# A change to a kernel

A Trainium2 kernel in raw Bass. Each change is traced through the code before it is run; then its result is given, and at the end why.

## The inputs

From the reference program:

~~~python
kernel_name = 'mk_hybrid_d1_jaxref_r4_32e7fc'
~~~

The reference program's inputs, by name, type and shape:

~~~text
L0_attn_a_x: float32 [4, 512, 512]
L0_attn_a_w_in: float32 [6144, 512]
L0_attn_a_w_out: float32 [512, 2048]
L0_attn_b_Wqa: float32 [512, 384]
L0_attn_b_Wqb: float32 [384, 2048]
L0_attn_b_Wkva: float32 [512, 192]
L0_attn_b_Wkvb: float32 [128, 3072]
L0_attn_b_Wo: float32 [2048, 512]
L0_ffn_gate_w: float32 [512, 8]
L0_ffn_w1: float32 [8, 512, 256]
L0_ffn_b1: float32 [8, 256]
L0_ffn_w2: float32 [8, 256, 512]
L0_ffn_b2: float32 [8, 512]
L0_ffn_shared_w1: float32 [512, 512]
L0_ffn_shared_b1: float32 [512]
L0_ffn_shared_w2: float32 [512, 512]
L0_ffn_shared_b2: float32 [512]
~~~

## The kernel

This version passes the check below. Parts that the changes do not touch are left out, as marked.

~~~python
from contextlib import ExitStack
import numpy as np
import concourse.bass as bass
from concourse import mybir
F32 = mybir.dt.float32
F32R = mybir.dt.float32r
BF16 = mybir.dt.bfloat16
I32 = mybir.dt.int32
U32 = mybir.dt.uint32
ALU = mybir.AluOpType
ACT = mybir.ActivationFunctionType
AX = mybir.AxisListType
P = 128
D = 512
KD = D // P
B = 4
S = 512
NT = S // P
H = 16
DH = 128
HALF = 64
QUARTER = 32
KQ = 3
E = 8
SHARED = 2
TOKENS = B * NT
CAP = B * S
TILES = B * S * 2 // P + E - 1
# ... lines 29 to 31 left out
STARTS = [0, 2 * NT, 3 * NT, TOKENS]
GROUPS = len(STARTS) - 1
GT = 2 * NT
WCOLS = 2 * (1024 + 1024)
SLOT = WCOLS + 264
HF = 256
KH = HF // P
# ... lines 39 to 42 left out
HI, LO = 0, 1
# ... lines 44 to 135 left out
def norm_tile_tensor(nc, pe, m, n, r, b, t):
# ... lines 137 to 140 left out
    for k in range(KD):
        last = nc.tensor.transpose(norm_bank(m, r, b, t)[:, k * P:k * P + P],
                                   normal_rows(m, r, b, t)[:, k * P:k * P + P], m.ident[:, :])
    last.then_inc(n.turned, 1)
OPEN = -1
def nothing(*_):
# ... lines 147 to 179 left out
def attend_tensor(nc, pe, m, a, mla, input_ready, first=nothing, after=nothing):
# ... lines 181 to 192 left out
    def turn(u):
        pe.wait_ge(a.probs_ready, NT * (u + 1))
        for group in ((0,), (1,), (3, 2)):
            col = 0
            for j in group:
                for t in range(j, NT):
                    last = nc.tensor.transpose(m.bank[min(j, 2)][:, col:col + P],
# ... lines 200 to 202 left out
    def times_v(u, h, odd, b):
        pe.wait_ge(a.v_lo, u + 1 if mla else pair_values(h, odd, b))
        v_hi, v_lo = values_of(m, odd and not mla, b)
        for j in range(NT):
# ... lines 207 to 210 left out
            last = product(nc, m.bank[5][:, q0:q0 + n], v_hi[:, at], v_lo[:, at],
# ... lines 212 to 221 left out
    def project_q(s, h, odd, b):
# ... lines 223 to 234 left out
        for k in range(kn):
            at = slice(k * DH, k * DH + DH)
            last = product(nc, m.bank[3][:, :], m.w[HI][:, at], m.w[LO][:, at],
                           m.xT[HI][:, b, k, :], m.xT[LO][:, b, k, :], k == 0, k == kn - 1)
        last.then_inc(a.proj_done, 1)
    def project_k(s, h, odd, b):
# ... lines 241 to 248 left out
        if mla:
            last = product(nc, m.bank[4][0:HALF, :], m.w[HI][:, 512:512 + HALF], m.w[LO][:, 512:512 + HALF],
                           m.ckv[HI][:, b, :], m.ckv[LO][:, b, :], True, True)
        else:
            for k in range(KD):
                at = slice(512 + k * DH, 512 + k * DH + DH)
                last = product(nc, m.bank[4][:, :], m.w[HI][:, at], m.w[LO][:, at],
                               m.xT[HI][:, b, k, :], m.xT[LO][:, b, k, :], k == 0, k == KD - 1)
        last.then_inc(a.proj_done, 1)
    def project_v(s, h, b, half):
        pe.wait_ge(a.k_lo if half else a.q_lo, s + 1)
        for i in range(2):
            t = 2 * half + i
            for k in range(KD):
# ... lines 263 to 266 left out
                last = product(nc, m.bank[3 + half][:, i * 2 * DH:(i + 1) * 2 * DH],
# ... lines 268 to 324 left out
def split_weights(nc, act, m, a, mla, h, part, again, free=nothing):
# ... lines 326 to 334 left out
    src, dst = parts[part]
# ... lines 336 to 342 left out
def attend_scalar(nc, act, m, a, mla, free, first=nothing, mid=nothing, after=nothing, prepare=nothing):
# ... lines 344 to 358 left out
        for part in range(2):
# ... lines 360 to 367 left out
        for g, (dst, n, src) in enumerate(((0, 512, 0), (512, 384, 1), (1024, 384, 2))):
            act.wait_ge(a.pt_done, 3 * u + g + 1)
            nc.scalar.activation(m.pt_hi[:, dst:dst + n], m.bank[src][:, 0:n], ACT.Copy).then_inc(a.pt_hi, 1)
    def step(h, odd, b, n1, new=True, mid=None, hook=nothing):
# ... lines 372 to 398 left out
        if new:
            act.wait_ge(a.proj_done, proj * s + 2)
            if mla:
# ... lines 402 to 411 left out
                if b == 0:
                    nc.scalar.activation(m.wo[HI][:, one(h % 2), :], m.bank[3][:, :].rearrange("p (a n) -> p a n", a=1),
                                         ACT.Copy).then_inc(a.wo_hi, 1)
# ... lines 415 to 417 left out
            else:
                nc.scalar.activation(m.k[HI][:, :], m.bank[4][:, :], ACT.Copy).then_inc(a.k_hi, 1)
# ... lines 420 to 423 left out
        if n1:
            act.wait_ge(a.av_done, u + 1)
            ge(act, a.y_done, 4 * u)
            nc.scalar.activation(m.o[HI][:, :], m.bank[5][:, :], ACT.Copy).then_inc(a.o_hi, 1)
        if new and mla:
            nc.scalar.activation(m.v[HI][:, :], m.ctok[:, b, :], ACT.Copy).then_inc(a.v_hi, 1)
        if new and not mla and not odd:
            for half in range(2):
                act.wait_ge(a.v_done, 4 * h + 2 * b + half + 1)
                for other in range(2):
                    nc.scalar.activation(values_part(values_of(m, other, b)[HI], half), values_bank(m, half, other),
                                         ACT.Copy).then_inc(a.v_hi, 1)
# ... lines 436 to 450 left out
def attend_vector(nc, dve, m, a, mla, first=nothing, mid=nothing, after=nothing):
    proj = a.projections
    def mask_and_max(u, b):
        for t in range(NT):
            out, _ = scores_of(m, t)
            n = (t + 1) * P
            nc.vector.tensor_tensor_reduce(
                out=m.s[:, S_AT[t]:S_AT[t] + n], in0=out[:, 0:n], in1=m.mask[:, S - n:S], scale=-SCALE,
                scalar=FLT_MAX, op0=ALU.add, op1=ALU.min, accum_out=m.top[:, b, t:t + 1]).then_inc(a.masked, 1)
    def add_output(v, b, tiles):
        for t in tiles:
            dve.wait_ge(a.y_done, NT * v + t + 1)
            xt = m.x[:, b * NT + t, :]
            nc.vector.scalar_tensor_tensor(out=xt, in0=m.bank[6 + t % 2][:, :], scalar=m.inv[:, b, t:t + 1],
                                           in1=xt, op0=ALU.mult, op1=ALU.add).then_inc(a.y_added, 1)
    def probs_lo(u):
        for g, (dst, n, src) in enumerate(((0, 512, 0), (512, 384, 1), (1024, 384, 2))):
            dve.wait_ge(a.pt_hi, 3 * u + g + 1)
            nc.vector.tensor_tensor(m.pt_lo[:, dst:dst + n], m.bank[src][:, 0:n],
                                    m.pt_hi[:, dst:dst + n].bitcast(F32), ALU.subtract).then_inc(a.pt_lo, 1)
    def rest(out, bank, hi, done):
        return nc.vector.tensor_tensor(out, bank, hi.bitcast(F32), ALU.subtract).then_inc(done, 1)
    def step(h, odd, b, n1, n2, new=True, mid=None, hook=nothing):
        s = 4 * h + b
        u, v, bu, bv = s - 1, s - 2, (b - 1) % B, (b - 2) % B
        if mid:
            dve.wait_ge(a.y_added, NT * (s - 2))
# ... lines 478 to 536 left out
def rest_weights(nc, pool, m, a, mla, h, part):
    pool.wait_ge(a.w_hi, a.parts * h + part + 1)
    src, dst = weight_parts(mla)[part]
    at = slice(dst[0], dst[1])
    raw = m.wo_raw if mla and part == 2 else m.w_raw
    nc.gpsimd.tensor_tensor(m.w[LO][:, at], raw[:, src[0]:src[1]], m.w[HI][:, at].bitcast(F32),
                            ALU.subtract).then_inc(a.w_lo, 1)
def attend_gpsimd(nc, pool, m, a, mla, prepare=nothing):
# ... lines 545 to 547 left out
        for part in range(2):
# ... lines 549 to 556 left out
    def head(h, odd):
# ... lines 558 to 568 left out
        for b in range(B):
# ... lines 570 to 575 left out
            nc.gpsimd.tensor_tensor(m.qf[HALF:P, :], m.ra[HALF:P, :], m.rb[HALF:P, :],
                                    ALU.add).then_inc(a.rope_added, 1)
# ... lines 578 to 596 left out
def attend_sync(nc, sp, m, a, mla, w_dram, wo_dram, wv_dram=None, prepare=nothing, after=nothing):
# ... lines 598 to 628 left out
        for part in blanks:
# ... lines 630 to 637 left out
def prepare_scalar(nc, act, m, small):
    def prepare(h, odd, part):
        act.wait_ge(m.raw_loaded, 8 * twice_piece(h, odd, part) + 16)
        nc.scalar.activation(m.prep_hi_t, m.raw, ACT.Copy).then_inc(m.prep_hi, 2)
        if isinstance(h, int) and h == 0 and part == 1:
            act.wait_ge(small, SMALL)
            nc.scalar.activation(m.gw[:, :, 0:E], m.gw_raw[:, :, :], ACT.Copy).then_inc(m.gw_split, 1)
            nc.scalar.activation(m.b1hi, m.b1raw, ACT.Copy).then_inc(m.b1_split, 1)
    return prepare
def prepare_gpsimd(nc, pool, m, small):
    def prepare(h, odd, part):
        pool.wait_ge(m.prep_hi, twice_piece(h, odd, part) + 2)
        nc.gpsimd.tensor_tensor(m.raw_lo, m.raw, m.prep_hi_t.bitcast(F32), ALU.subtract).then_inc(m.prep_lo, 2)
        if isinstance(h, int) and h == 0 and part == 1:
# ... lines 652 to 656 left out
            nc.gpsimd.tensor_copy(m.meta[:, :, 0], m.table[:, TOKEN]).then_inc(m.gw_split, 1)
            pool.wait_ge(m.b1_split, 1)
            nc.gpsimd.tensor_tensor(m.b1lo, m.b1raw, m.b1hi.bitcast(F32), ALU.subtract).then_inc(m.b1_split, 1)
            nc.gpsimd.tensor_tensor(m.b2raw, m.b2raw, m.b2both, ALU.add).then_inc(m.b1_split, 1)
# ... lines 661 to 675 left out
def latent_tensor(nc, pe, m, l, f, input_ready, first):
    for b in range(B):
        input_ready(b)
        for c in range(KQ + 2):
            if b == 0 and c == 0:
                pe.wait_ge(l.w_in, 32 * 4)
            if b == 0 and c == KQ - 1:
                pe.wait_ge(f.y_added, NT * B * SHARED)
            if b:
                if c <= KQ:
                    pe.wait_ge(l.lo, (KQ + 1) * (b - 1) + c + 1)
                else:
                    pe.wait_ge(l.rope_out, b)
            for k in range(KD):
                at = slice(k * 384 + c * P, k * 384 + c * P + P) if c < KQ else \
                    slice(k * 192 + HALF * (c - KQ), k * 192 + HALF * (c - KQ) + P)
                w = m.w if c < KQ else m.wo1
# ... lines 693 to 712 stand in the diff
        for c in range(KQ + 1):
            out = m.xT[HI][:, b, c, :] if c < KQ else m.ckv[HI][:, b, :]
            nc.scalar.activation(out, m.bank[LATENT_BANK[c]][:, :], ACT.Copy).then_inc(l.hi, 1)
        act.wait_ge(l.tok_done, b + 1)
        if b == 0:
            act.wait_ge(rt.combined, 4 * NT)
# ... lines 719 to 725 stand in the diff
        if b == 0:
            dve.wait_ge(m.rope_loaded, 32)
# ... lines 728 to 734 stand in the diff
        for c in range(KQ + 1):
            dve.wait_ge(l.hi, (KQ + 1) * b + c + 1)
            lo, hi = (m.xT[LO][:, b, c, :], m.xT[HI][:, b, c, :]) if c < KQ else (m.ckv[LO][:, b, :], m.ckv[HI][:, b, :])
# ... lines 738 to 746 stand in the diff
            combined()
        pool.wait_ge(l.rope_out, b + 1)
        if b:
            pool.wait_ge(l.rope_lo, b)
        if b == B - 1:
            pool.wait_ge(a.w_lo, 3)
        nc.gpsimd.tensor_tensor(m.qf[HALF:P, :], m.ra[HALF:P, :], m.rb[HALF:P, :], ALU.add).then_inc(l.rope_added, 1)
        pool.wait_ge(l.rope_hi, b + 1)
        nc.gpsimd.tensor_tensor(m.xT[LO][HALF:P, b, KQ, :], m.qf[HALF:P, :],
                                m.xT[HI][HALF:P, b, KQ, :].bitcast(F32), ALU.subtract).then_inc(l.rope_lo, 1)
    pool.wait_ge(l.rope_lo, B)
READ = 2
# ... lines 759 to 768 left out
def chained(dve, sem, count):
    def then(op):
# ... lines 771 to 778 left out
def pick_vector(nc, dve, m, g, L, q):
    count = [CHAIN * (GROUPS * L + q)]
    then = chained(dve, g.chain, count)
# ... lines 782 to 784 left out
        then(nc.vector.tensor_reduce(top, logits, axis=AX.X, op=ALU.max))
        then(nc.vector.tensor_tensor(pick, logits, wide(top), ALU.is_equal))
        then(nc.vector.tensor_tensor(pick, pick, across(m.table[:, RAMP], n), ALU.mult))
        then(nc.vector.tensor_reduce(rank, pick, axis=AX.X, op=ALU.max))
        then(nc.vector.tensor_tensor(pick, pick, wide(rank), ALU.is_equal))
    dve.wait_ge(g.logits_done, B * L + STARTS[q + 1] // NT)
    bank, first = (7, 256) if q == 0 else (4, (q - 1) * NT * 2 * E)
# ... lines 792 to 797 left out
    then(nc.vector.scalar_tensor_tensor(out=logits, in0=pick1, scalar=-FLT_MAX,
                                        in1=logits, op0=ALU.mult, op1=ALU.add))
# ... lines 800 to 802 left out
def place_vector(nc, dve, m, g, L, q):
    count = [CHAIN * (GROUPS * L + q) + PICKED]
    then = chained(dve, g.chain, count)
# ... lines 806 to 817 left out
def gate_vector(nc, dve, m, g, L):
    count = [4 * L]
    then = chained(dve, g.gated, count)
# ... lines 821 to 828 left out
COUNT = slice(2 * E + 16, 2 * E + 16 + TILES)
# ... lines 830 to 834 left out
def tables_vector(nc, dve, m, rt, L):
    count = [TABLES * L]
    then = chained(dve, rt.tabled, count)
    total, need, incl, mask, over = m.totals[:, :], m.need[:, 4:4 + E], m.need[:, 12:12 + E], m.mask40, m.sorts
    then(nc.vector.tensor_tensor(total, m.base[:, GROUPS - 1, :], m.table[:, REGION], ALU.subtract))
    steps = m.table[:, STEPS16].rearrange("p (a j) -> p a j", a=1).to_broadcast([P, E, 16])
    then(nc.vector.tensor_tensor(m.over16[:, :, :], wide(total, 16), steps, ALU.is_gt))
    then(nc.vector.tensor_reduce(need, m.over16[:, :, :], axis=AX.X, op=ALU.add))
    then(nc.vector.tensor_tensor(m.scan[:, 0, 4:4 + E], need, m.need[:, 3:3 + E], ALU.add))
    then(nc.vector.tensor_tensor(m.scan[:, 1, 4:4 + E], m.scan[:, 0, 4:4 + E], m.scan[:, 0, 2:2 + E], ALU.add))
    then(nc.vector.tensor_tensor(incl, m.scan[:, 1, 4:4 + E], m.scan[:, 1, 0:E], ALU.add))
    tiles = m.table[:, COUNT].rearrange("p (i a) -> p i a", a=1).to_broadcast([P, TILES, E - 1])
    ends = m.need[:, 12:12 + E - 1].rearrange("p (a e) -> p a e", a=1).to_broadcast([P, TILES, E - 1])
    needs = m.need[:, 4:4 + E - 1].rearrange("p (a e) -> p a e", a=1).to_broadcast([P, TILES, E - 1])
    then(nc.vector.tensor_tensor(mask, ends, tiles, ALU.is_le))
    then(nc.vector.tensor_reduce(over[:, 0, :], mask, axis=AX.X, op=ALU.add))
    then(nc.vector.tensor_tensor(mask, mask, needs, ALU.mult))
    then(nc.vector.tensor_reduce(over[:, 1, :], mask, axis=AX.X, op=ALU.add))
    then(nc.vector.tensor_tensor(over[:, 1, :], m.table[:, COUNT], over[:, 1, :], ALU.subtract))
    then(nc.vector.scalar_tensor_tensor(out=over[:, 1, :], in0=over[:, 0, :], scalar=float(CAP // P),
                                        in1=over[:, 1, :], op0=ALU.mult, op1=ALU.add))
    nc.vector.tensor_copy(m.tab[:, E_AT:E_AT + 2 * TILES],
                          over.rearrange("p a n -> p (a n)")).then_inc(rt.tables_out, 1)
    nc.vector.tensor_copy(m.tab[:, END_AT:END_AT + E], incl).then_inc(rt.tables_out, 1)
    nc.vector.tensor_scalar(m.esc[:, :], over[:, 0, :], -1.0, float(E), ALU.mult, ALU.add).then_inc(rt.tables_out, 1)
    assert count[0] == TABLES * (L + 1)
TABLES = 12
TABLES_OUT = 3
Y_BANK = [2, 5, 6, 7]
HQ_SLOT = [0, 1, 0, 1, 0, 0, 1, 0]
HQ_BEFORE = [None, None, 0, 1, 2, 4, 3, 5]
T_BANK = [3, 4]
H_BANK = [2, 7]
OUT_BANK = [5, 6]
RING = 6
# ... lines 870 to 874 left out
def ffn_tensor(nc, pe, m, n, f, g, rt, a, L, tail=nothing):
    r, s0 = 2 * L + 1, 2 * B * L
    i0 = TILES * L
    def up(v, b, j):
# ... lines 879 to 881 left out
        for k in range(KD):
# ... lines 883 to 887 left out
            last = product(nc, m.bank[j][:, :], w[HI][:, at], w[LO][:, at],
                           m.xT[HI][:, b, k, :], m.xT[LO][:, b, k, :], k == 0, k == KD - 1)
        last.then_inc(f.up_done, 1)
    def down(v, tiles, placed=0):
        s = s0 + v
        if tiles[0] == 0:
            pe.wait_ge(f.h_lo, KH * (s + 1))
# ... lines 895 to 899 left out
        for t in tiles:
# ... lines 901 to 903 left out
            for k in range(KH):
                at = slice(t * P, t * P + P)
                last = product(nc, m.bank[Y_BANK[t]][:, :], m.hq[HI][:, HQ_SLOT[v], k, at], m.hq[LO][:, HQ_SLOT[v], k, at],
                               w[HI][:, k, :], w[LO][:, k, :], k == 0, k == KH - 1)
            last.then_inc(f.y_done, 1)
# ... lines 909 to 912 left out
    def logits(b):
        ge(pe, g.lt_out, B * L + b)
        for k in range(KD):
            for part in (HI, LO):
                last = nc.tensor.matmul(m.bank[3][0:2 * E, :], m.gw[:, k, :], m.xT[part][:, b, k, :],
                                        start=k == 0 and part == HI, stop=k == KD - 1 and part == LO)
        last.then_inc(g.lt_done, 1)
    def turn_logits(b):
        pe.wait_ge(g.lt_out, B * L + b + 1)
        for t in range(NT):
            col = t * 2 * E
            last = nc.tensor.transpose(turned_logits(m, b)[:, col:col + 2 * E], m.lt[b % 2][:, t * P:t * P + P],
                                       m.ident[0:2 * E, 0:2 * E])
# ... lines 926 to 931 stand in the diff
        for j in range(1, n + 1):
            last = nc.tensor.matmul(m.bank[7][:, j * E:n * E + E], m.ones16[:, :],
                                    picked[:, 0:n + 1 - j, :].rearrange("p n e -> p (n e)"),
                                    start=False, stop=j == n)
        last.then_inc(g.rank_done, 1)
    def turn(i):
# ... lines 938 to 941 left out
        for k in range(KD):
            last = nc.tensor.transpose(m.bank[T_BANK[i % 2]][:, k * P:k * P + P], m.xs[i % RING][:, k * P:k * P + P],
                                       m.ident[:, :])
        last.then_inc(rt.turned, 1)
    def route_up(i, slot):
        pe.wait_ge(rt.xs_lo, i0 + i + 1)
        ge(pe, rt.gelu_done, i0 + i - 1)
        if i < 2:
            pe.wait_ge(f.gelu_done, KH * (s0 + B + 1))
# ... lines 951 to 955 left out
        nc.tensor.matmul(out, m.ones[0:2, :], slot[0:2, WCOLS:WCOLS + HF], start=False, stop=True).then_inc(rt.up_done, 1)
    def shared_added(bank):
        pe.wait_ge(f.y_added, NT * (s0 + B) + Y_BANK.index(bank) + 1)
    def turn_hidden(i):
# ... lines 960 to 963 left out
        for k in range(KH):
            last = nc.tensor.transpose(m.bank[H_BANK[i % 2]][:, k * P:k * P + P], m.hs[:, i % 2, k * P:k * P + P],
                                       m.ident[:, :])
        last.then_inc(rt.h_turned, 1)
    def route_down(i, slot):
# ... lines 969 to 972 left out
        for k in range(KH):
# ... lines 974 to 976 left out
            last = product(nc, m.bank[OUT_BANK[i % 2]][:, :], m.hT[HI][:, i % 2, at], m.hT[LO][:, i % 2, at],
                           w, wl, k == 0, k == KH - 1)
        last.then_inc(rt.y_done, 1)
# ... lines 980 to 984 left out
    pe.wait_ge(a.y_added, NT * B * H)
# ... lines 986 to 1001 left out
    pe.wait_ge(f.gelu_done, KH * (s0 + 2))
# ... lines 1003 to 1005 left out
    norm_tile(3, 2)
    norm_tile(3, 3)
# ... lines 1008 to 1017 stand in the diff
    rank(2)
    up(3, 3, 1)
# ... lines 1020 to 1027 left out
    before = None
# ... lines 1029 to 1040 left out
        before = slot
# ... lines 1042 to 1045 left out
    up(B + 2, 2, 1)
    pe.wait_ge(rt.y_out, i0 + TILES)
    down(B + 1, (0, 1, 2, 3))
# ... lines 1049 to 1056 stand in the diff
    def hidden(v, j):
        s, slot = s0 + v, HQ_SLOT[v]
        act.wait_ge(f.up_done, KH * s + j + 1)
        ge(act, f.h_lo, KH * s - KH + j + 1)
# ... lines 1061 to 1064 left out
        act.wait_ge(f.gelu_done, KH * s + j + 1)
        if j == 0 and HQ_BEFORE[v] is not None:
            act.wait_ge(f.y_done, NT * (s0 + HQ_BEFORE[v] + 1))
# ... lines 1068 to 1070 left out
        nc.scalar.activation(m.hq[HI][:, slot, j, :], m.hid[:, j, :], ACT.Copy).then_inc(f.h_hi, 1)
    def norm_tile(b, t):
        norm_tile_scalar(nc, act, m, n, r, b, t)
    def logits(b):
        act.wait_ge(g.lt_done, B * L + b + 1)
        ge(act, g.logits_done, B * L + b - 1)
        nc.scalar.activation(m.lt[b % 2], m.bank[3][0:2 * E, :], ACT.Copy).then_inc(g.lt_out, 1)
    def tag(q):
        act.wait_ge(g.chain, CHAIN * (GROUPS * L + q) + RANKED)
        n, at = group(q)
        first = STARTS[q] % GT
        nc.scalar.activation(m.rows[q > 0][:, first:first + n, D:ROW], m.meta[:, at, :], ACT.Copy).then_inc(g.tagged, 1)
    def input_hi(i):
        act.wait_ge(rt.turned, i0 + i + 1)
        ge(act, rt.up_done, i0 + i - 1)
        nc.scalar.activation(m.xsT[HI][i % 2], m.bank[T_BANK[i % 2]][:, :], ACT.Copy).then_inc(rt.xs_hi, 1)
# ... lines 1087 to 1091 left out
    def gelu(i):
        act.wait_ge(rt.up_done, i0 + i + 1)
        ge(act, rt.h_turned, i0 + i - 1)
        nc.scalar.activation(m.hs[:, i % 2, :], m.bank[i % 2][:, 0:HF], ACT.Gelu).then_inc(rt.gelu_done, 1)
    def hidden_hi(i):
        act.wait_ge(rt.h_turned, i0 + i + 1)
        ge(act, rt.y_done, i0 + i - 1)
        nc.scalar.activation(m.hT[HI][:, i % 2, :], m.bank[H_BANK[i % 2]][:, 0:HF], ACT.Copy).then_inc(rt.h_hi, 1)
# ... lines 1100 to 1106 left out
    act.wait_ge(a.y_done, NT * B * H)
# ... lines 1108 to 1127 left out
    act.wait_ge(f.h_lo, KH * (s0 + B + 1))
    act.wait_ge(f.y_done, NT * (s0 + B))
# ... lines 1130 to 1133 left out
    for i in range(TILES):
# ... lines 1135 to 1139 left out
        if i == 3:
            act.wait_ge(g.gated, 4 * L + 1)
            nc.scalar.activation(m.gap_exp[:, :], m.gap[:, :], ACT.Exp).then_inc(g.exp_done, 1)
        hidden_hi(i)
    for v in range(B + 1, 2 * B):
# ... lines 1145 to 1150 stand in the diff
    i0 = TILES * L
    def rest(v, j):
        slot = HQ_SLOT[v]
        dve.wait_ge(f.h_hi, KH * (s0 + v) + j + 1)
        nc.vector.tensor_tensor(m.hq[LO][:, slot, j, :], m.hid[:, j, :], m.hq[HI][:, slot, j, :].bitcast(F32),
                                ALU.subtract).then_inc(f.h_lo, 1)
    def add(v, tiles=range(NT)):
        b = v % B
        if v < B and b < 2:
            dve.wait_ge(rt.restaged, GT * L + NT * (b + 1))
        for t in tiles:
            dve.wait_ge(f.y_done, NT * (s0 + v) + t + 1)
            xt = m.x[:, b * NT + t, :]
            nc.vector.tensor_tensor(xt, m.bank[Y_BANK[t]][:, :], xt, ALU.add).then_inc(f.y_added, 1)
# ... lines 1165 to 1170 left out
    def mark(i):
        rows = m.xs[i % RING]
# ... lines 1173 to 1175 left out
        nc.vector.scalar_tensor_tensor(out=m.ids[:, i % IDS:i % IDS + 1], in0=m.first[:, i % 2:i % 2 + 1],
                                       scalar=rows[:, D:D + 1], in1=m.table[:, PADS.start + i:PADS.start + i + 1],
                                       op0=ALU.add, op1=ALU.min).then_inc(rt.marked, 1)
# ... lines 1179 to 1182 left out
    def output(i):
        expert = dve.value_load(m.tab[0:1, E_AT + i:E_AT + i + 1], min_val=0, max_val=E - 1)
        dve.wait_ge(rt.y_done, i0 + i + 1)
        if i >= Y_RING:
            dve.wait_ge(rt.y_stored[i % Y_RING], ring_count(Y_RING, L, i - Y_RING))
        nc.vector.tensor_tensor(m.yb[i % Y_RING], m.bank[OUT_BANK[i % 2]][:, :],
                                m.b2[:, bass.ds(expert % 2, 1), :].rearrange("p a n -> p (a n)"),
                                ALU.add).then_inc(rt.y_out, 1)
# ... lines 1191 to 1209 left out
    add(0)
    norm_tile(3, 0)
    norm_tile(3, 1)
    add(1, (0, 1))
# ... lines 1214 to 1216 left out
    add(1, (2, 3))
    place_vector(nc, dve, m, g, L, 1)
    rest(2, 0)
# ... lines 1220 to 1231 stand in the diff
    mark(0)
    input_lo(1)
    mark(1)
    add(B, (0, 1))
    for i in range(TILES):
# ... lines 1237 to 1241 left out
        else:
            add(B, (2, 3))
# ... lines 1244 to 1249 left out
    rest(B + 2, 0)
    rest(B + 2, 1)
    add(B + 1)
# ... lines 1253 to 1263 stand in the diff
        i = NT * b + t
        c = TOKENS * L + i
        xt = m.x[:, i, :]
# ... lines 1267 to 1274 stand in the diff
def ffn_gpsimd(nc, pool, m, n, f, g, rt, a, L, xs_d, ys_d):
    r = 2 * L + 1
    i0 = TILES * L
    def restage(i):
# ... lines 1279 to 1281 left out
        nc.gpsimd.tensor_scalar(m.rows[0][:, i, 0:D], m.x[:, i, :], m.moments[:, b, t, 0:1], m.rstd[:, b, t:t + 1],
                                ALU.subtract, ALU.mult).then_inc(rt.restaged, 1)
    def scatter(i):
# ... lines 1285 to 1291 left out
        for k in range(2):
            nc.gpsimd.indirect_dma_start(xs_d, bass.IndirectOffsetOnAxis(ap=m.pos[:, k, i:i + 1], axis=0),
                                         m.rows[half][:, i % GT, :], None).then_inc(rt.scattered[half], 16)
    def scatter_out(i):
        pool.wait_ge(rt.marked, 2 * (i0 + i + 1))
        pool.wait_ge(rt.y_out, i0 + i + 1)
        nc.gpsimd.indirect_dma_start(ys_d, bass.IndirectOffsetOnAxis(ap=m.ids[:, i % IDS:i % IDS + 1], axis=0),
# ... lines 1299 to 1301 left out
        restage(i)
    pool.wait_ge(m.filled, 32 * PIECES)
    for i in range(TOKENS):
# ... lines 1305 to 1310 stand in the diff
def load_split(sp, ws, piece, at, dst, sem):
    for part in (HI, LO):
        src = ws[piece, :, 1024 * part + at.start:1024 * part + at.stop]
        sp.dma_start(dst[part].bitcast(F32), src).then_inc(sem, 16)
def ffn_sync(nc, sp, m, n, f, g, rt, a, L, ws, bi, bs, xs_d, ys_d, between=nothing, after=nothing):
    r, s0, i0 = 2 * L + 1, 2 * B * L, TILES * L
    whole = slice(0, 1024)
    def load_slot(e):
        s = e % 2
        sp.dma_start(m.slots[:, s, 0:WCOLS].bitcast(F32).rearrange("p (a n) -> p a n", a=2),
                     ws[2 * e:2 * e + 2, :, :].rearrange("a p n -> p a n")).then_inc(rt.w_ready, 16)
# ... lines 1322 to 1330 stand in the diff
    sp.wait_ge(a.wo_lo, H)
    load_split(sp, ws, 2 * E + 3, whole, [t[:, :] for t in m.wob_flat], f.w2b_in)
    sp.wait_ge(a.proj_done, a.projections * B * H)
    load_split(sp, ws, 2 * E, whole, [t[:, 0:1024] for t in m.w], f.w1_in)
    sp.wait_ge(a.y_done, NT * B * H)
# ... lines 1336 to 1345 left out
    for i in range(RING):
        if i == 2:
            sp.wait_ge(f.up_done, KH * (s0 + B + 1))
# ... lines 1349 to 1353 left out
    sp.wait_ge(f.y_done, NT * (s0 + B))
    between()
    for e in range(2, E):
        end = sp.value_load(m.tab[0:1, END_AT + e - 2:END_AT + e - 1], min_val=1, max_val=TILES)
        sp.wait_ge(rt.w_ready, 48 * (E * L + e))
        sp.wait_ge(rt.y_out, end + i0)
# ... lines 1360 to 1371 stand in the diff
        self.moments_done = sem("moments_done")
        self.var_done = sem("var_done")
        self.root_done = sem("root_done")
# ... lines 1375 to 1379 left out
class AttendSems:
    def __init__(self, sem, mla):
# ... lines 1382 to 1404 left out
        self.y_done = sem("y_done")
        self.y_added = sem("y_added")
        self.projections = 2
        self.parts = 3 if mla else 2
        if mla:
            self.combined = sem("combined")
# ... lines 1411 to 1418 left out
class LatentSems:
    def __init__(self, sem):
# ... lines 1421 to 1430 left out
        self.rope_lo = sem("rope_lo")
class GateSems:
    def __init__(self, sem):
# ... lines 1434 to 1440 left out
        self.gated = sem("gated")
        self.exp_done = sem("exp_done")
class RouteSems:
    def __init__(self, sem):
# ... lines 1445 to 1454 left out
        self.up_done = sem("up_done")
        self.gelu_done = sem("gelu_done")
        self.h_turned = sem("h_turned")
        self.h_hi = sem("h_hi")
        self.h_lo = sem("h_lo")
# ... lines 1460 to 1465 stand in the diff
    def __init__(self, sem):
        self.w1_in = sem("w1_in")
# ... lines 1468 to 1470 left out
        self.up_done = sem("up_done")
# ... lines 1472 to 1474 left out
        self.y_done = sem("y_done")
        self.y_added = sem("y_added")
class Buffers:
    pass
def program(nc, x_in, wa, wva, woa, wb, wob, rope, gate, b1, wr, b1r, b2r, b2s, table, out):
    with ExitStack() as ctx:
# ... lines 1481 to 1489 left out
        def full(name, of, cols, dt=F32):
            return nc.alloc_sbuf_tensor_at(name, [P, cols.stop - cols.start], dt, offset=places[of] + 4 * cols.start)
# ... lines 1492 to 1520 left out
        m.var, m.root, m.rstd0, m.rstd = (sb(n, [P, B, NT]) for n in ("var", "root", "rstd0", "rstd"))
# ... lines 1522 to 1542 left out
        doubles = [full(f"row_{name}", name, slice(0, 2 * ROW))[:, :] for name in ("pt_hi", "pt_lo")]
        m.rows = [full(f"rows{i}", "arena", slice(i * SLOT, i * SLOT + GT * ROW))[:, :].rearrange("p (t n) -> p t n", t=GT)
                  for i in range(2)]
        m.meta = sb("meta", [P, TOKENS, ROW - D])
        m.xs = singles + [t[:, k * ROW:(k + 1) * ROW] for t in doubles for k in range(2)]
        m.yb = [full("yb0", "hq_hi", slice(1536, 2048))[:, :], full("yb1", "hq_lo", slice(1536, 2048))[:, :], m.w_raw[:, 1024:1536]]
        flat = [t[:, :, :, :].rearrange("p a k n -> p (a k n)") for t in m.hq]
        turned = full("xs_turned", "xn", slice(0, 1024), F32R)
        m.xsT = [[turned[:, 0:512], turned[:, 512:1024]], [t[:, 1024:1536] for t in m.w]]
        m.wob_flat = [full("w2b_hi", "wo_raw", slice(0, 1024), F32R), full("w2b_lo", "w_raw", slice(0, 1024), F32R)]
# ... lines 1553 to 1568 stand in the diff
        m.logits, m.pick1, m.pick2, m.place = (spare[0][:, 64 * i:64 * i + 64].rearrange("p (n e) -> p n e", e=E) for i in range(4))
        m.over16 = sb("over16", [P, E, 16])
        m.mask40 = spare[1][:, 0:TILES * (E - 1)].rearrange("p (i e) -> p i e", e=E - 1)
        m.sorts = spare[1][:, 274:274 + 2 * TILES].rearrange("p (a i) -> p a i", a=2)
        m.table = sb("table", [P, TABLE])
        m.base, m.totals, m.need, m.scan = sb("base", [P, GROUPS, E]), sb("totals", [P, E]), sb("need", [P, 20]), sb("scan", [P, 2, 12])
        m.posf, m.pos, m.g12 = sb("posf", [P, 2, GT]), sb("pos", [P, 2, TOKENS], U32), sb("g12", [P, 2, TOKENS])
        m.tab = sb("tab", [P, 2 * TILES + E], I32)
        m.top1, m.top2, m.gap, m.gap_exp = (sb(n, [P, TOKENS]) for n in ("top1", "top2", "gap", "gap_exp"))
        m.rank = sb("rank", [P, GT])
        m.esc, m.first, m.ids = sb("esc", [P, TILES]), sb("first", [P, 2]), sb("ids", [P, IDS], U32)
# ... lines 1580 to 1593 left out
        ws, bi, bs, ys_d = (nc.dram_tensor(n, shape, F32, kind="Internal").ap() for n, shape in (
# ... lines 1595 to 1597 left out
        a1, a2 = AttendSems(named("attn"), False), AttendSems(named("mla"), True)
        lat = LatentSems(named("latent"))
        g = GateSems(named("gate"))
        f, rt = ExpertSems(named("expert")), RouteSems(named("route"))
        block = ctx.enter_context(nc.Block())
        @block.sync
        def _(sp):
# ... lines 1605 to 1615 left out
            sp.dma_start(m.table[:, :], table).then_inc(small_loaded, 16)
# ... lines 1617 to 1625 left out
            def load_wkva():
                first = slice(512, 1024)
# ... lines 1628 to 1634 left out
            sp.wait_ge(rt.combined, 4 * NT)
# ... lines 1636 to 1640 left out
            for b in range(B - 1):
                sp.wait_ge(rt.combined, 2 * (TOKENS + NT * (b + 1)))
                sp.dma_start(out[b, :, :].rearrange("(t p) d -> p t d", p=P),
                             m.x[:, b * NT:(b + 1) * NT, :]).then_inc(stored, 16)
            for t in range(NT):
                sp.wait_ge(rt.combined, 2 * (TOKENS + NT * (B - 1) + t + 1))
# ... lines 1647 to 1649 left out
        def _(pool):
# ... lines 1651 to 1654 left out
            nc.gpsimd.tensor_copy(m.blank[:, D:D + 2], m.table[:, PAD]).then_inc(m.zeros_set, 2)
            attend_gpsimd(nc, pool, m, a1, False, prepare_gpsimd(nc, pool, m, small_loaded))
            ffn_gpsimd(nc, pool, m, n, f, g, rt, a1, 0, xs_d[0], ys_d)
            def last_combined():
                pool.wait_ge(rt.combined, 2 * TOKENS)
# ... lines 1660 to 1666 stand in the diff
            pool.wait_ge(a2.v_lo, B * H)
            ffn_gpsimd(nc, pool, m, n, f, g, rt, a2, 1, xs_d[1], ys_d)
        places = {(1, i): (0, i) for i in range(NT)}
# ... lines 1670 to 1672 left out
        def woven(r, stats, start, tile):
            def first(b, i):
                if r == 0:
                    if b == 0 and i == OPEN:
                        stats(1)
                        start(1)
                elif i == OPEN and b < B - 1:
                    stats(b + 1)
                    start(b + 1)
                for (batch, t), place in (later if r else places).items():
                    if place == (b, i):
                        tile(batch, t)
                        if t == NT - 1 and r == 0 and batch < B - 1:
                            start(batch + 1)
                if r == 0 and (b, i) in ((0, 2), (1, OPEN)):
                    stats(b + 2)
            return first
        @block.scalar
        def _(act):
            def root(r):
                return lambda b: norm_root_scalar(nc, act, m, n, r, b)
            def tile(r):
                return lambda b, t: norm_tile_scalar(nc, act, m, n, r, b, t)
            def tiles(r):
                return lambda b: [tile(r)(b, t) for t in range(NT)]
            root(0)(0)
            tiles(0)(0)
# ... lines 1700 to 1706 stand in the diff
            ffn_scalar(nc, act, m, n, f, g, rt, a2, 1, xs_d[1])
        @block.vector
        def _(dve):
# ... lines 1710 to 1722 left out
            def tile(r):
                return lambda b, t: norm_tile_vector(nc, dve, m, n, r, b, t)
            def tiles(r):
                def after(b):
                    for t in range(NT):
                        tile(r)(b, t)
                return after
            both(0)(0)
            tiles(0)(0)
            dve.wait_ge(m.const_set, CONSTS)
# ... lines 1733 to 1747 stand in the diff
                return lambda b, t: norm_tile_tensor(nc, pe, m, n, r, b, t)
            def ready(r):
                return lambda b: pe.wait_ge(n.xt_lo, NT * (B * r + b + 1))
            def ready_and_banks(b):
                ready(0)(b if b < 2 else B - 1)
            def behind(r, bank_free):
                def after(i):
                    if i == 0:
                        bank_free()
                    for t in range(NT):
                        tile(r)(i, t)
                return after
            def latents_ready(b):
                last = b if b == 0 else B - 1
                pe.wait_ge(lat.lo, (KQ + 1) * (last + 1))
                pe.wait_ge(lat.rope_lo, last + 1)
# ... lines 1764 to 1766 left out
            def a2_banks():
                pe.wait_ge(a2.nope_out, B * H)
                pe.wait_ge(a2.rope_out, B * H)
                pe.wait_ge(a2.k_lo, B * H)
# ... lines 1771 to 1779 left out
def kernel(**inputs):
# ... lines 1781 to 1784 left out
    def tiles(w, cols):
# ... lines 1786 to 1801 left out
    def down_rows(w):
        return w.reshape(-1, KH, P, D).transpose(0, 2, 1, 3).reshape(-1, P, KH * D)
    b1 = sb1.reshape(SHARED, KH, P).transpose(2, 0, 1)
    shared = np.stack([up_rows(sw1.reshape(D, 2, HF).transpose(1, 0, 2)), down_rows(sw2.reshape(2, HF, D))], axis=1).reshape(2 * SHARED, P, 1024)
    experts = np.stack([up_rows(arr("L0_ffn_w1")), down_rows(arr("L0_ffn_w2"))], axis=1).reshape(2 * E, P, 1024)
    latent = np.concatenate([tiles(arr("L0_attn_b_Wqa"), 384).reshape(P, -1), tiles(wkva, 192).reshape(P, -1),
                             np.zeros((P, 1792), np.float32)], axis=1)
    wr = np.concatenate([experts, shared, latent.reshape(P, 4, 1024).transpose(1, 0, 2)])
# ... lines 1810 to 1816 stand in the diff
    freqs = inv_freq[:, None] * np.arange(S, dtype=np.float32)[None, :]
    rope = np.stack([np.concatenate([np.cos(freqs), np.cos(freqs)]), np.concatenate([np.sin(freqs), -np.sin(freqs)])]).astype(np.float32)
    arrays = {
        "x_in": c(arr("L0_attn_a_x")), "wa": c(wqk), "wva": c(wv), "woa": c(wo_a),
        "wb": c(wb), "wob": c(wob), "rope": c(rope), "gate": c(tiles(arr("L0_ffn_gate_w"), E)),
        "b1": c(b1), "wr": c(wr), "b1r": c(arr("L0_ffn_b1")), "b2r": c(arr("L0_ffn_b2")),
        "b2s": c(b2s), "table": c(table),
# ... lines 1824 to 1830 left out
~~~

## The check

Each version is built for the chip and then run in the instruction-level simulator with its race detector on. The run must end, and the outputs must be finite and agree with the reference within bounds. A version can fail by a data race, a semaphore race, a deadlock, NaN or inf, wrong values, a read of memory that it has not written, or a refusal by the build. The simulator fills memory that was never written with NaN and refuses most reads of bytes that still belong to an earlier tile. The race detector takes semaphore waits and drains, with what follows from them, as order. Queue order serves between TensorE's matmuls and transposes, except in the row-tile case below; on another engine it does not order a compute instruction's write after an earlier compute instruction's read, whatever the distance. It also counts as data races, when nothing orders them, two engines on one PSUM bank and 32-partition quadrant, reads included; two matmuls from different row tiles of one tiling mode into one bank and quadrant; and two Pool instructions in which different Q7 cores both read or both write the same 16 partitions, the cores being counted from each operand's start partition. A wait on an engine's compute instruction covers its earlier compute instructions. Most reads of SBUF or PSUM bytes last written under another tensor's name are refused, padding included.

## Change 1, to the kernel above

~~~diff
--- before.py
+++ after.py
@@ -693,20 +693,20 @@
                 last = product(nc, m.bank[LATENT_BANK[c]][:, :], w[HI][:, at], w[LO][:, at],
                                m.xT[HI][:, b, k, :], m.xT[LO][:, b, k, :], k == 0, k == KD - 1)
             last.then_inc(l.done, 1)
-            if 0 < c <= KQ:
+            if c:
                 first(b, c - 1)
         pe.wait_ge(l.ckv_out, b + 1)
         ge(pe, l.tok_out, b)
         for t in range(NT):
             last = nc.tensor.transpose(m.bank[7][:, t * P:t * P + P], m.ckv32[:, t * P:t * P + P], m.ident[:, :])
         last.then_inc(l.tok_done, 1)
-        first(b, NT - 1)
 def latent_scalar(nc, act, m, l, rt, first, then):
     for b in range(B):
         for i in range(OPEN, NT - 1):
             first(b, i)
         act.wait_ge(l.done, (KQ + 2) * b + KQ + 1)
         nc.scalar.activation(m.ckv32[:, :], m.bank[5][:, :], ACT.Copy).then_inc(l.ckv_out, 1)
+        first(b, NT - 1)
         act.wait_ge(l.done, (KQ + 2) * (b + 1))
         if b == B - 1:
             then()
@@ -719,7 +719,6 @@
         nc.scalar.activation(m.ctok[:, b, :], m.bank[7][:, :], ACT.Copy).then_inc(l.tok_out, 1)
         act.wait_ge(l.rope_added, b + 1)
         nc.scalar.activation(m.xT[HI][HALF:P, b, KQ, :], m.qf[HALF:P, :], ACT.Copy).then_inc(l.rope_hi, 1)
-        first(b, NT - 1)
 def latent_vector(nc, dve, m, l, first):
     def rotary(b):
         dve.wait_ge(l.done, (KQ + 2) * (b + 1))
@@ -728,7 +727,7 @@
         ge(dve, l.rope_added, b)
         rotate(nc, m, m.bank[6]).then_inc(l.rope_out, 1)
     for b in range(B):
-        for i in range(OPEN, NT - 1):
+        for i in range(OPEN, NT):
             first(b, i)
         if b == B - 1:
             rotary(b)
@@ -738,9 +737,12 @@
             nc.vector.tensor_tensor(lo, m.bank[LATENT_BANK[c]][:, :], hi.bitcast(F32), ALU.subtract).then_inc(l.lo, 1)
         if b < B - 1:
             rotary(b)
-        first(b, NT - 1)
-def latent_gpsimd(nc, pool, m, l, a, then, combined):
+def latent_gpsimd(nc, pool, m, l, a, sum_up, then, combined):
     for b in range(B):
+        if b + 2 < B:
+            if b:
+                pool.wait_ge(l.rope_lo, b)
+            sum_up(b + 2)
         if b == B - 1:
             pool.wait_ge(l.rope_lo, b)
             then()
@@ -926,6 +928,8 @@
         last.then_inc(g.logits_done, 1)
     def rank(q):
         pe.wait_ge(g.chain, CHAIN * (GROUPS * L + q) + PICKED)
+        if q == 1:
+            pe.wait_ge(f.y_added, NT * (s0 + 2))
         n, picked = group(q)[0], m.picked[q > 0]
         nc.tensor.matmul(m.bank[7][:, 0:(n + 1) * E], m.tri16[:, :], picked[:, :, :].rearrange("p n e -> p (n e)"),
                          start=True, stop=False)
@@ -1008,10 +1012,9 @@
     down(1, (2, 3))
     ready(3)
     logits(3)
-    pe.wait_ge(f.y_added, NT * (s0 + 2))
-    rank(1)
     up(2, 2, 0)
     turn_logits(3)
+    rank(1)
     up(2, 2, 1)
     up(3, 3, 0)
     pe.wait_ge(g.placed, GROUPS * L + 2)
@@ -1049,8 +1052,8 @@
     up(B + 3, 3, 0)
     up(B + 3, 3, 1)
     down(B + 2, (0, 1, 2, 3))
+    tail(0)
     down(B + 3, (0, 1, 2, 3))
-    tail(0)
 def ffn_scalar(nc, act, m, n, f, g, rt, a, L, xs_d, root=nothing, tail=nothing):
     r, s0 = 2 * L + 1, 2 * B * L
     i0 = TILES * L
@@ -1145,6 +1148,8 @@
         hidden(v, 0)
         hidden(v, 1)
     root(0)
+    for b in range(1, B if L else 2):
+        scale_scalar(nc, act, m, rt, g, L, b)
     tail(0)
 def ffn_vector(nc, dve, m, n, f, g, rt, a, L, stats=nothing, start=nothing, tail=nothing):
     r, s0 = 2 * L + 1, 2 * B * L
@@ -1220,12 +1225,12 @@
     pick_vector(nc, dve, m, g, L, 2)
     rest(2, 1)
     place_vector(nc, dve, m, g, L, 2)
+    tables_vector(nc, dve, m, rt, L)
     rest(3, 0)
     rest(3, 1)
     add(2)
     rest(B, 0)
     rest(B, 1)
-    tables_vector(nc, dve, m, rt, L)
     add(3)
     dve.wait_ge(rt.tables_out, TABLES_OUT * (L + 1))
     input_lo(0)
@@ -1253,11 +1258,16 @@
     combine_vector(nc, dve, m, rt, L, 0)
     rest(B + 3, 0)
     rest(B + 3, 1)
-    add(B + 2)
     stats(0)
     start(0)
+    add(B + 2)
     tail(0)
+    if L:
+        gather_vector(nc, dve, m, f, rt, L, 1)
+        gather_vector(nc, dve, m, f, rt, L, 2)
     add(B + 3)
+    if L:
+        gather_vector(nc, dve, m, f, rt, L, 3)
 def combine_vector(nc, dve, m, rt, L, b):
     dve.wait_ge(rt.ys_in[b], YS_LOADS[b] * (L + 1))
     for t in range(NT):
@@ -1267,8 +1277,30 @@
         for k in range(2):
             if k:
                 dve.wait_ge(rt.combined, 2 * c + 1)
-            nc.vector.scalar_tensor_tensor(out=xt, in0=m.ys[b][k][t], scalar=m.g12[:, k, i:i + 1],
+            nc.vector.scalar_tensor_tensor(out=xt, in0=m.ys[L][b][k][t], scalar=m.g12[:, k, i:i + 1],
                                            in1=xt, op0=ALU.mult, op1=ALU.add).then_inc(rt.combined, 1)
+    dve.wait_ge(rt.combined, 2 * (TOKENS * L + NT * (b + 1)))
+def scale_scalar(nc, act, m, rt, g, L, b):
+    act.wait_ge(g.gated, 4 * (L + 1))
+    act.wait_ge(rt.ys_in[b], YS_LOADS[b] * (L + 1))
+    for t in range(NT):
+        i = NT * b + t
+        for k in range(2):
+            y = m.ys[L][b][k][t]
+            nc.scalar.activation(y, y, ACT.Copy, scale=m.g12[:, k, i:i + 1]).then_inc(rt.scaled, 1)
+def sum_gpsimd(nc, pool, m, rt, L, b):
+    for t in range(NT):
+        c = (TOKENS - NT) * L + NT * (b - 1) + t
+        pool.wait_ge(rt.scaled, 2 * c + 2)
+        first, second = (m.ys[L][b][k][t] for k in range(2))
+        nc.gpsimd.tensor_tensor(first, first, second, ALU.add).then_inc(rt.summed, 1)
+    pool.wait_ge(rt.summed, (TOKENS - NT) * L + NT * b)
+def gather_vector(nc, dve, m, f, rt, L, b):
+    dve.wait_ge(f.y_added, NT * (2 * B * L + B + b + 1))
+    for t in range(NT):
+        dve.wait_ge(rt.summed, (TOKENS - NT) * L + NT * (b - 1) + t + 1)
+        xt = m.x[:, NT * b + t, :]
+        nc.vector.tensor_tensor(xt, m.ys[L][b][0][t], xt, ALU.add).then_inc(rt.combined, 2)
     dve.wait_ge(rt.combined, 2 * (TOKENS * L + NT * (b + 1)))
 YS_LOADS = [32, 32, 128, 32]
 IDS = 8
@@ -1305,6 +1337,8 @@
         scatter(i)
     for i in range(TILES):
         scatter_out(i)
+    for b in range(1, B if L else 2):
+        sum_gpsimd(nc, pool, m, rt, L, b)
 def load_rows(eng, m, rt, xs_d, i, block):
     rows = xs_d.rearrange("(r p) d -> r p d", p=P)[bass.ds(block, 1), :, :].rearrange("r p d -> p (r d)")
     eng.dma_start(m.xs[i % RING], rows).then_inc(rt.xs_loaded[i % RING], 16)
@@ -1322,9 +1356,9 @@
         sp.dma_start(m.slots[0:2, s, WCOLS:WCOLS + HF].bitcast(F32), bi[e, :, :]).then_inc(rt.w_ready, 16)
         sp.dma_start(m.b2[:, s, :], bs[e:e + 1, :].to_broadcast([P, D])).then_inc(rt.w_ready, 16)
     def load_output(b):
-        rows = ys_d[0:2 * B * S, :].rearrange("(k b t p) d -> k b p t d", k=2, b=B, t=NT)
+        rows = ys_d[0:2 * B * S, :].rearrange("(k b p t) d -> k b p t d", k=2, b=B, t=NT)
         for k in range(2):
-            for dst, tiles in m.ys_parts[b][k]:
+            for dst, tiles in m.ys_parts[L][b][k]:
                 sp.dma_start(dst, rows[k, b, :, tiles, :]).then_inc(rt.ys_in[b], 16)
     sp.wait_ge(m.prep_stored, 32 * PIECES)
     sp.wait_ge(a.w_lo, a.parts * H)
@@ -1360,12 +1394,13 @@
         load_slot(e)
     for i in range(TILES - Y_RING, TILES):
         sp.wait_ge(rt.y_stored[i % Y_RING], ring_count(Y_RING, L, i))
-    for b in range(B - 1):
+    for b in range(B if L else B - 1):
         load_output(b)
-    sp.wait_ge(f.up_done, KH * (s0 + 2 * B))
-    after()
-    sp.wait_ge(f.y_done, NT * (s0 + 2 * B))
-    load_output(B - 1)
+    if L == 0:
+        sp.wait_ge(f.up_done, KH * (s0 + 2 * B))
+        after()
+        sp.wait_ge(f.y_done, NT * (s0 + 2 * B))
+        load_output(B - 1)
 class NormSems:
     def __init__(self, sem):
         self.stats_done = sem("stats_done")
@@ -1460,6 +1495,8 @@
         self.y_done = sem("y_done")
         self.y_out = sem("y_out")
         self.y_stored = [sem(f"y_stored{i}") for i in range(Y_RING)]
+        self.scaled = sem("scaled")
+        self.summed = sem("summed")
         self.ys_in = [sem(f"ys_in{b}") for b in range(B)]
         self.combined = sem("combined")
 class ExpertSems:
@@ -1553,16 +1590,17 @@
         m.wob = [t[:, :].rearrange("p (k n) -> p k n", k=KH) for t in m.wob_flat]
         arrived = [full(f"arrived{i}", "arena", slice(i * SLOT, i * SLOT + 4096))[:, :].rearrange("p (k t n) -> p k t n", k=2, t=NT)
                    for i in range(2)]
-        late = [full(f"arrived_{name}", name, slice(0, 2048))[:, :].rearrange("p (t n) -> p t n", t=NT) for name in ("hq_hi", "hq_lo")]
+        late = [[full(f"arrived_{name}", name, slice(0, 2048))[:, :].rearrange("p (t n) -> p t n", t=NT) for name in names]
+                for names in (("hq_hi", "hq_lo"), ("xT_hi", "xT_lo"))]
         def parts_of(k):
             return [(doubles[k][:, 0:D].rearrange("p (t n) -> p t n", t=1), slice(0, 1)),
                     (doubles[k][:, ROW:ROW + D].rearrange("p (t n) -> p t n", t=1), slice(1, 2)),
                     (singles[k][:, 0:D].rearrange("p (t n) -> p t n", t=1), slice(2, 3)),
                     (m.b2[:, k:k + 1, :], slice(3, 4))]
-        m.ys_parts = [[[(t[:, k, :, :], slice(0, NT))] for k in range(2)] for t in arrived]
-        m.ys_parts += [[parts_of(k) for k in range(2)], [[(late[k], slice(0, NT))] for k in range(2)]]
-        m.ys = [[[dst[:, t, :] for dst, tiles in m.ys_parts[b][k] for t in range(tiles.stop - tiles.start)]
-                 for k in range(2)] for b in range(B)]
+        m.ys_parts = [[[[(t[:, k, :, :], slice(0, NT))] for k in range(2)] for t in arrived]
+                      + [[parts_of(k) for k in range(2)], [[(last[k], slice(0, NT))] for k in range(2)]] for last in late]
+        m.ys = [[[[dst[:, t, :] for dst, tiles in m.ys_parts[L][b][k] for t in range(tiles.stop - tiles.start)]
+                  for k in range(2)] for b in range(B)] for L in range(2)]
         m.hT = [t[:, 1024:1536].rearrange("p (a n) -> p a n", a=2) for t in flat]
         m.hs = m.s[:, 0:512].rearrange("p (a n) -> p a n", a=2)
         spare = [full(f"spare_{n}", n, slice(2 * ROW, PT_COLS))[:, :] for n in ("pt_hi", "pt_lo")]
@@ -1660,7 +1698,7 @@
                 nc.gpsimd.memset(m.pt_hi[:, PT_ZERO:PT_ZERO + P].bitcast(F32), 0.0).then_inc(m.rezeroed, 1)
                 nc.gpsimd.memset(m.pt_lo[:, PT_ZERO:PT_ZERO + P].bitcast(F32), 0.0).then_inc(m.rezeroed, 1)
                 pool.wait_ge(m.rezeroed, 2)
-            latent_gpsimd(nc, pool, m, lat, a2, lambda: [rest_weights(nc, pool, m, a2, True, 0, part) for part in range(3)],
+            latent_gpsimd(nc, pool, m, lat, a2, lambda b: sum_gpsimd(nc, pool, m, rt, 0, b), lambda: [rest_weights(nc, pool, m, a2, True, 0, part) for part in range(3)],
                           last_combined)
             attend_gpsimd(nc, pool, m, a2, True)
             pool.wait_ge(a2.q_lo, B * H)
@@ -1700,7 +1738,11 @@
             attend_scalar(nc, act, m, a1, False, nothing, woven(0, root(0), nothing, tile(0)), root(1), tiles(1),
                           prepare_scalar(nc, act, m, small_loaded))
             ffn_scalar(nc, act, m, n, f, g, rt, a1, 0, xs_d[0], root(2), tiles(2))
-            latent_scalar(nc, act, m, lat, rt, woven(2, root(2), nothing, tile(2)),
+            def root_and_scale(b):
+                root(2)(b)
+                if b + 1 < B:
+                    scale_scalar(nc, act, m, rt, g, 0, b + 1)
+            latent_scalar(nc, act, m, lat, rt, woven(2, root_and_scale, nothing, tile(2)),
                           lambda: [split_weights(nc, act, m, a2, True, 0, part, False) for part in range(3)])
             attend_scalar(nc, act, m, a2, True, lambda i: act.wait_ge(lat.done, (KQ + 2) * B), nothing, root(3),
                           tiles(3))
@@ -1733,15 +1775,13 @@
             attend_vector(nc, dve, m, a1, False, woven(0, stats(0), start(0), tile(0)), both(1), tiles(1))
             dve.wait_ge(small_loaded, SMALL)
             def finished(b):
-                combine_vector(nc, dve, m, rt, 0, b)
+                gather_vector(nc, dve, m, f, rt, 0, b)
                 stats(2)(b)
             ffn_vector(nc, dve, m, n, f, g, rt, a1, 0, stats(2), start(2), tiles(2))
             latent_vector(nc, dve, m, lat, woven(2, finished, start(2), tile(2)))
             dve.wait_ge(lat.rope_added, B)
             attend_vector(nc, dve, m, a2, True, nothing, both(3), tiles(3))
             ffn_vector(nc, dve, m, n, f, g, rt, a2, 1)
-            for b in range(1, B):
-                combine_vector(nc, dve, m, rt, 1, b)
         @block.tensor
         def _(pe):
             def tile(r):
@@ -1810,7 +1850,7 @@
     b2s = np.broadcast_to(arr("L0_ffn_shared_b2"), (E, D))
     lane = np.arange(P)[:, None]
     table = np.concatenate([E - np.arange(E), CAP * np.arange(E), [-1], P * np.arange(1, 16), np.arange(TILES)])
-    table = np.concatenate([np.broadcast_to(table, (P, table.size)), B * S + P * np.arange(TOKENS)[None] + lane,
+    table = np.concatenate([np.broadcast_to(table, (P, table.size)), B * S + S * (np.arange(TOKENS)[None] // NT) + NT * lane + np.arange(TOKENS)[None] % NT,
                             np.full((P, 1), 1 << 20), np.full((P, 1), -1),
                             2 * B * S + P * np.arange(TILES)[None] + lane], axis=1).astype(np.float32)
     inv_freq = (1.0 / np.float32(10000.0) ** (np.arange(QUARTER, dtype=np.float32) * np.float32(2.0 / HALF))).astype(np.float32)
~~~

### Trace

1. The diff, in order.
- latent_tensor, latent_scalar, latent_vector: `first(b, 3)` moves earlier in batch b (after c=4 on PE, after `ckv_out` on ACT, before the `l.lo` work on DVE).
- latent_gpsimd: `sum_up(b + 2)` for b=0,1.
- rank: the `f.y_added` wait moves inside. rank(1) now follows `up(2, 2, 0)` and `turn_logits(3)`.
- ffn_tensor: `tail(0)` precedes `down(B + 3)`.
- ffn_scalar, ffn_gpsimd, ffn_vector: scale, sum and gather replace most of combine. tables_vector runs earlier, add(B+2) runs after stats and start.
- ys_d row order (k b p t), with the matching table column.
- ffn_sync: for L=1 all outputs load without the up_done/y_done waits.
- New semaphores `scaled`, `summed`. `m.ys` and `m.ys_parts` are indexed by L, and for L=1 batch 3 lands in xT_hi/xT_lo.
- The main program passes the new callbacks.

2. Does the new row order agree on both sides? The table gives B*S + S*(n//4) + 4*lane + n%4. For n=0, lane 0 this is 2048; for n=5, lane 2 it is 2048+512+8+1; for n=15, lane 127 it is 2048+1536+508+3 = 4095. The map is one to one on 2048..4095. The load reads `(k b p t)`, so batch 1, p=2, t=1 is row 512+9 of its k half. The values agree, and the broadcast shape is still [128,16].

3. `scaled` and `summed` counts. For L=0, ffn_scalar scales b=1. woven calls `root_and_scale(b + 1)`: b=0 gives root(1), scale(2); b=1 gives root(2), scale(3); b=2 gives root(3) only. Increments are 8 per batch, 24 in all. sum_gpsimd at b=1,t=0 waits 2, at b=2,t=0 waits 10, at b=3,t=3 has c=11 and waits 24. For L=1, c starts at 12 and waits 26. `summed` runs 1..12, then 13..24, and gather waits exactly the tile's number. Each semaphore has one incrementing engine.

4. Operands: an ACT Copy with a [P,1] scale, a Pool add SBUF to SBUF, and a DVE add SBUF to SBUF, all from partition 0 and none in PSUM. In the latent phase Pool also has instructions starting at partition 64 (`qf[HALF:P]`), whose cores are counted differently. Before sum_up(3) stands `pool.wait_ge(l.rope_lo, b)`, which covers them. At its end the sum waits for its own last `summed`, so the next HALF instruction is ordered too.

5. Does gather find x complete? It waits y_added NT*(2BL+B+b+1). At L=1, b=1 this is 56, which add(B+1) reaches; b=2 needs 60, reached by add(B+2) before tail; b=3 needs 64, after add(B+3). At L=0, b=3 needs 32. `combined` still rises by 8 per batch, so the waits of 16, 32 and 2*(TOKENS+...) hold. A combined tile implies the Pool sum finished, so the landing buffers are free at the same points.

6. Can the new chain deadlock? At L=0, DVE does stats(0), start(0), add(B+2), tail(0), add(B+3). ACT does root(0), scale(1), tail(0), where scale(1) needs ys_in[1], loaded by SP before its up_done wait. PE does tail(0), then down(B+3). Nothing there ahead of add(B+3) needs down(B+3). Could the unprinted bank_free of the tail wait for add(B+3)? The earlier code already ran DVE tail(0) before add(B+3), so such a wait would have hung it. By the same argument the tail's banks cannot have been those holding unadded B+3 results. For batch 3 of L=0, ys_in[3] comes after y_done, before ACT's latent b=1 needs it; no cycle shows.

7. Batch 3 of L=1 lands in `slice(0, 2048)` of xT. xT is indexed [b, c, 512] with c=0..3, so that is batch 0. Its readers on PE are logits(0), up(0) and up(B). route_up waits gelu_done of B for i<2, and SP waits for every y_stored, reached through y_out and rt.y_done of PE work issued after up(B). up(B+1..B+3) read batches 1 to 3. The DMA, scale, sum and gather all use the name arrived_xT_*, so the bytes are written under that name before being read. hq is no longer used for this landing at L=1. The allocation entry for xT_hi sits in left-out lines.

8. Latent weave. PE c=1..4 gives first(b,0..3), so tile 3 is turned before the ckv transposes. ACT's first(b,3) follows ckv_out, which PE needs afterwards; root(b+1) is already done. DVE waits for that tile before its `l.lo` operations, and PE at b needs only l.lo of b-1. The order is acyclic. norm_bank is left out, though tiles at 0..2 already share this phase with the latent banks.

9. tables_vector earlier: it reads base[2], written by place_vector(2), whose chained lines are left out. mask40 and sorts lie in the pt_lo tail, away from the xs rows in columns below 2*ROW. PE's attention reads of pt_lo precede `a.y_done`. The operations it passes do not touch its buffers.

10. rank(1) after turn_logits(3). Bank 7 is protected: rank(1) still waits y_added NT*(s0+2) before writing, since add(1) reads Y_BANK[3]=7. Bank 4: pick_vector(1) reads bank 4 columns from 0 and pick(2) columns from 64, so turn_logits(3) writes the bank that pick(1) reads. Formerly rank(1)'s wait on PICKED for q=1 stood before it. Now does anything order pick(1) before the transposes? turn_logits(3) waits lt_out for b=3, and ACT's logits(3) waits logits_done only for the two batches behind. PE also passes `ready(3)`, which waits for the last xt_lo of batch 3 on DVE. That wait covers pick(1) if pick(1) is issued before norm_tile(3,3). DVE's lines 1214 to 1216, between add(1,(0,1)) and add(1,(2,3)), are left out, as are up's waits. The printed lines neither establish nor exclude the cover.

11. Per the Trainium skill's PSUM page, PE writing and DVE reading one bank and quadrant at once is a collision even on disjoint columns, so step 10 would matter if uncovered. It remains a possibility resting on unprinted lines. Everything traced through printed code closes. The riskiest new access is turn_logits(3) into bank 4, closed if ready(3) covers pick(1); next is the xT landing, closed by the y_stored waits. The forecast is a pass, with a PSUM bank race the main alternative.

Verdict before the run: it passes the check (chance of passing: 64 in 100).

### Result

The version passed the check. It also gave the right result on a Trainium2 chip.

## Why change 1 passed

A near version failed with a data race:

~~~text
RaceCondition: Single-core race (core 0)
READ(x) without proper synchronization with prior op WRITE(x) which is DVE instruction #3767, but this READ is only synchronized with DVE instructions through #3766.
Prior Instruction I-10201 : DVE TensorTensor wait:S[expert_y_done]>=61 out=[dt.float32@x_set+6144:[[8192, 128], [1, 512]]] in=[dt.float32@bank2_set:[[512, 128], [1, 512]], dt.float32@x_set+6144:[[8192, 128], [1, 512]]] op=AluOpType.add  update:S[expert_y_added]++1
[cut]
~~~

From that version to this one:

~~~diff
--- before.py
+++ after.py
@@ -1264,9 +1264,9 @@
     tail(0)
     if L:
-        gather_vector(nc, dve, m, rt, L, 1)
-        gather_vector(nc, dve, m, rt, L, 2)
+        gather_vector(nc, dve, m, f, rt, L, 1)
+        gather_vector(nc, dve, m, f, rt, L, 2)
     add(B + 3)
     if L:
-        gather_vector(nc, dve, m, rt, L, 3)
+        gather_vector(nc, dve, m, f, rt, L, 3)
 def combine_vector(nc, dve, m, rt, L, b):
     dve.wait_ge(rt.ys_in[b], YS_LOADS[b] * (L + 1))
@@ -1296,5 +1296,6 @@
         nc.gpsimd.tensor_tensor(first, first, second, ALU.add).then_inc(rt.summed, 1)
     pool.wait_ge(rt.summed, (TOKENS - NT) * L + NT * b)
-def gather_vector(nc, dve, m, rt, L, b):
+def gather_vector(nc, dve, m, f, rt, L, b):
+    dve.wait_ge(f.y_added, NT * (2 * B * L + B + b + 1))
     for t in range(NT):
         dve.wait_ge(rt.summed, (TOKENS - NT) * L + NT * (b - 1) + t + 1)
@@ -1775,5 +1776,5 @@
             dve.wait_ge(small_loaded, SMALL)
             def finished(b):
-                gather_vector(nc, dve, m, rt, 0, b)
+                gather_vector(nc, dve, m, f, rt, 0, b)
                 stats(2)(b)
             ffn_vector(nc, dve, m, n, f, g, rt, a1, 0, stats(2), start(2), tiles(2))
~~~

The weakest place is the read of `m.x` in `gather_vector`. It adds into tiles that `add(B + 3)` has just written on the same engine. By the stated check, queue order on VectorE gives no such order. The Trainium skill's VectorE page likewise says DRAIN does not make a same-engine read after write safe.

The near version lacked `dve.wait_ge(f.y_added, NT * (2 * B * L + B + b + 1))`. Its message names a TensorTensor that waits `expert_y_done` >= 61 and writes `x_set+6144`. That is 4·(8+7)+0+1, so L=1, v=7, t=0. The offset 6144/512 = 12 is batch 3, tile 0. The unnamed reader is likely `gather_vector(..., L, 3)`, placed directly after `add(B + 3)`. Its only wait before that read was `rt.summed`, which follows scaling and Pool sums and never the shared-expert add.

With the wait, b=3 needs 4·16 = 64, which the last add of `add(B + 3)` reaches. Batches 1 and 2 need 56 and 60.

In the passing kernel `combine_vector` had no `y_added` wait either. There `combine_vector` for batch 1 came after `add(B + 3)` and ended with a wait on `rt.combined`. Completion of those later DVE instructions covered the earlier adds before batch 3 was read.

The trace in hindsight. The forecast was right. Step 5 decided it: its thresholds 56, 60, 64 and 32 recount correctly, and they are the wait that the near version lacked. It did not say that queue order alone would have failed there, and step 11 ranked bank 4 and the xT landing as riskier. Step 10 rested on left-out DVE lines and the unprinted waits of `up`. The pass settles that pick(1)'s bank 4 reads are ordered before `turn_logits(3)` for the checker, not which wait does it. Steps 6, 8 and 9 also leaned on unprinted `bank_free`, `norm_bank` and chained lines. Their doubts about deadlock and overlap are settled by the simulator run; the correct output on the chip is a separate observation and does not prove the absence of races.

To carry over. When an accumulation into a tile is moved to just behind the same VectorE queue's previous write of that tile, check for a wait on that write's own semaphore, and check whether the old order had got it from a later instruction's completion wait.
